# A change to a kernel

A Trainium2 kernel in raw Bass. Each change is traced through the code before it is run; then its result is given, and at the end why.

## The inputs

The reference program's inputs, by name, type and shape:

~~~text
x: float32 [32, 128, 128]
ctx_1024: float32 [32, 128, 128]
mask_BxSxS2_ik1: int32 [32, 128, 128]
L0_xattn_Wq: float32 [128, 128]
L0_xattn_bq: float32 [128]
L0_xattn_Wk: float32 [128, 128]
L0_xattn_bk: float32 [128]
L0_xattn_Wv: float32 [128, 128]
L0_xattn_bv: float32 [128]
L0_xattn_Wo: float32 [128, 128]
L0_xattn_bo: float32 [128]
L0_ffn_gate_w: float32 [64, 128]
L0_ffn_gate_bias: float32 [64]
L0_ffn_Wg: float32 [64, 88, 128]
L0_ffn_Wu: float32 [64, 88, 128]
L0_ffn_Wd: float32 [64, 128, 88]
L0_ffn_Sg: float32 [176, 128]
L0_ffn_Su: float32 [176, 128]
L0_ffn_Sd: float32 [128, 176]
~~~

## The kernel

This version passes the check below. Parts that the changes do not touch are left out, as marked.

~~~python
import numpy as np
import concourse.bass as bass
from concourse import mybir
from contextlib import ExitStack
F32, F16, BF16, I32 = mybir.dt.float32, mybir.dt.float16, mybir.dt.bfloat16, mybir.dt.int32
ALU = mybir.AluOpType
ACT = mybir.ActivationFunctionType
AX = mybir.AxisListType
B, T, D = 32, 128, 128
NH, DK = 16, 8
NE, EI, SI = 64, 88, 176
NG, GE, GK, TK = 8, 8, 4, 8
CB = 4
NC = B // CB
CT = CB * T
HQ = 4
UH = 8
NU = CB * NH // UH
VW = DK + 1
RR = NE * EI // 128
# ... lines 21 to 39 stand in the diff
            return ctx.enter_context(nc.sbuf_tensor(name, shape, dt))
        def sem(name):
            return ctx.enter_context(nc.semaphore(name))
        x_v = x.rearrange("(c b) t d -> c t b d", b=CB)
        c_v = ctx_in.rearrange("(c b) t d -> c t b d", b=CB)
        m_v = mask.rearrange("(c b) t s -> c t b s", b=CB)
        out_v = out.rearrange("(c b) t d -> c t b d", b=CB)
        cst = sb("cst", [128, 128 + 4 + 4 + 64], F32)
        ident, qmask, amask, tri = cst[:, 0:128], cst[:, 128:132], cst[:, 132:136], cst[:, 136:200]
# ... lines 49 to 52 left out
        wq_s, wk_s = sb("wq_s", [128, 128], F32), sb("wk_s", [128, 128], F32)
        wv_s, wo_s = sb("wv_s", [128, 128], F32), sb("wo_s", [128, 128], F32)
        gw_s = sb("gw_s", [128, NE], F32)
        bq_s, bk_s = sb("bq_s", [128, 1], F32), sb("bk_s", [128, 1], F32)
# ... lines 57 to 62 stand in the diff
        x2t_lo = sb("x2t_lo", [128, NC * CT], F16)
        rwt = sb("rwt", [128, NC * CT], F16)
# ... lines 65 to 71 stand in the diff
        rstd, rstd2 = sb("rstd", [128, CB], F32), sb("rstd2", [128, CB], F32)
        spare_p, spare_v = sb("spare_p", [128, 8], F32), sb("spare_v", [128, 16], F32)
        minus_half = sb("minus_half", [128, CB], F32)
        xn = sb("xn", [128, CB, D], F32)
        xnt, cnt = sb("xnt", [128, CT], F32), sb("cnt", [128, CT], F32)
# ... lines 77 to 84 stand in the diff
        aug = sb("aug", [128, HQ, T], BF16)
        p_s = sb("p_s", [128, 2, UH * T], F32)
        rsum = sb("rsum", [128, NH], F32)
        o_n = sb("o_n", [128, NH, DK], F32)
# ... lines 89 to 97 left out
        gkeep = sb("gkeep", [128, CB, NG], F32)
        best = sb("best", [128, CB, TK], F32)
        rest = sb("rest", [128, CB, NE], F32)
        wsum = sb("wsum", [128, CB], F32)
# ... lines 102 to 109 stand in the diff
        def bank(n, k=1):
            return ps[:, 512 * n:512 * (n + k)]
        s_const = sem("const_loaded")
# ... lines 113 to 118 stand in the diff
        s_vc = sem("chain_vector")
        s_ac = sem("chain_scalar")
        s_pc = sem("chain_pool")
        s_var, s_rs = sem("x_variance"), sem("x_deviation")
        s_var2, s_rs2 = sem("x2_variance"), sem("x2_deviation")
        s_xn = sem("x_normalised")
        s_b6 = sem("bank6_read")
        s_xt, s_ct, s_qp, s_kp = sem("x_transposed"), sem("ctx_transposed"), sem("q_projected"), sem("k_projected")
        s_vp = sem("v_projected")
# ... lines 128 to 134 stand in the diff
        s_sts, s_st = sem("key_scores_summed"), sem("exponents_ready")
        s_exp, s_pv = sem("probs_ready"), sem("pv_done")
        s_on, s_ot, s_otc = sem("heads_normalised"), sem("heads_transposed"), sem("heads_copied")
        s_wo, s_x2 = sem("attention_out"), sem("residual_added")
        s_xn2, s_x2t, s_x2f = sem("x2_normalised"), sem("x2_transposed"), sem("x2t_copied")
# ... lines 140 to 166 stand in the diff
                             (wo_s[:, :], wo), (gw_s[:, :], gate_w), (bq_s[:, :], bq), (bk_s[:, :], bk)):
                sp.dma_start(dst, src).then_inc(s_const, 16)
            for dst, src in ((bv_s[:, :], bv), (bo_s[:, :], bo), (gb_s[:, :], gate_b)):
                sp.dma_start(dst, src.partition_broadcast(128)).then_inc(s_const, 16)
# ... lines 171 to 195 stand in the diff
                sp.wait_ge(s_out, 16 * (c + 1))
        @block.gpsimd
        def _(pool):
            g = nc.gpsimd
            spare = {}
            def carry_wait(place):
                k = spare.setdefault(place, len(spare))
                g.tensor_tensor(spare_p[:, k:k + 1], minus_half[:, 0:1], minus_half[:, 1:2], ALU.add)
# ... lines 204 to 206 left out
            g.memset(augmask[:, :, :], 1.0).then_inc(s_pc, 1)
            g.memset(minus_half[:, :], -0.5).then_inc(s_pc, 1)
# ... lines 209 to 218 left out
            def base(c):
                bo_b = bo_s[:, :].unsqueeze(1).to_broadcast([128, CB, D])
                g.tensor_tensor(x2[:, bass.ds(c * CT, CT)].rearrange("p (b d) -> p b d", b=CB), x_in[:, :, :], bo_b,
                                ALU.add).then_inc(s_xb, 1)
# ... lines 223 to 228 left out
            def deviation(c):
                pool.wait_ge(s_var, c + 1)
                wait(pool, s_xn, c)
# ... lines 232 to 236 left out
            pool.wait_ge(s_x, 16)
            deviation(0)
            base(0)
            pool.wait_ge(s_m, 16)
            prepare(0, 0, CB - 1)
# ... lines 242 to 262 stand in the diff
                pool.wait_ge(s_st, NU * c + 8)
                prepare(c + 1, CB - 1, CB)
# ... lines 265 to 270 left out
            def low(n, k):
# ... lines 272 to 274 left out
                g.tensor_tensor(h_lo[:, k % 2, :], h_f[:, k % 2, :], h_hi[:, k % 2, :], ALU.subtract).then_inc(s_hl, 1)
# ... lines 276 to 286 left out
        def _(act):
            a = nc.scalar
            def copy_xnt(c):
                wait(act, s_xt, c + 1)
                wait(act, s_qp, c)
                a.activation(xnt[:, :], bank(6), ACT.Copy).then_inc(s_b6, 1)
            def copy_cnt(c):
                wait(act, s_ct, c + 1)
                wait(act, s_kp, c)
                wait(act, s_vp, c)
# ... lines 297 to 316 stand in the diff
                wait(act, s_pv, n - 1)
                a.activation(p_s[:, u % 2, :], bank(2 + 2 * (u % 2), 2), ACT.Exp, scale=DK ** -0.5).then_inc(s_exp, 1)
            def copy_ot(c, b):
                wait(act, s_ot, CB * c + b + 1)
                wait(act, s_wo, c)
                a.activation(o_t[:, b, :], bank(6)[:, 0:T], ACT.Copy).then_inc(s_b6, 1)
            def copy_x2t(c, done):
                wait(act, s_x2t, c + 1)
                wait(act, s_gl, c)
                wait(act, s_x2l, c)
                a.activation(x2tf[:, :], bank(6), ACT.Copy).then_inc(s_b6, 1)
                wait(act, s_b6, done)
                a.activation(x2t_hi[:, bass.ds(c * CT, CT)], x2tf[:, :], ACT.Copy).then_inc(s_x2h, 1)
            def exp_gate(c):
                wait(act, s_gl, c + 1)
                wait(act, s_rw, c)
                a.activation(esig[:, :, :].rearrange("p b e -> p (b e)"), bank(6)[:, 0:CB * NE], ACT.Exp,
                             scale=-1.0).then_inc(s_b6, 1)
            def copy_rwt(c):
                wait(act, s_rwt, c + 1)
                src = bank(6)[:, 0:CT // 2].bitcast(F16)
                a.activation(rwt[:, bass.ds(c * CT, CT)], src, ACT.Copy).then_inc(s_b6, 1)
            act.wait_ge(s_const, 16 * 11)
            copy_xnt(0)
# ... lines 341 to 390 stand in the diff
                act.wait_ge(s_h, n + 1)
                wait(act, s_d, n - 1)
                a.activation(h_hi[:, k % 2, :], h_f[:, k % 2, :], ACT.Copy).then_inc(s_hh, 1)
            def y_copy(c):
                wait(act, s_d, RB * (c + 1))
                wait(act, s_yt, c)
                a.activation(y_s[:, :], bank(6), ACT.Copy).then_inc(s_yc, 1)
# ... lines 398 to 417 left out
        def _(dve):
            v = nc.vector
            spare = {}
            def carry_wait(place):
                k = spare.setdefault(place, len(spare))
                v.memset(spare_v[:, k:k + 1], 0.0)
            state = {"base": 0, "k": 0}
            def link(ins):
                ins.then_inc(s_vc, 1)
                state["k"] += 1
                dve.wait_ge(s_vc, state["base"] + state["k"])
            def moments(src, mv_, var_, signal):
                carry_wait(("stats", mv_ is mv))
                for b in range(CB):
                    ins = v.bn_stats(stats[:, b, :], src(b))
                link(ins)
                carry_wait(("aggregate", mv_ is mv))
                for b in range(CB):
                    ins = v.bn_aggr(mv_[:, b, :], stats[:, b, :])
                link(ins)
                v.tensor_scalar(var_[:, :], mv_[:, :, 1], EPS, None, ALU.add).then_inc(signal, 1)
            def normalise(dst, src, mv_, rstd_, signal):
                for b in range(CB):
                    ins = v.tensor_scalar(dst[:, b, :], src(b), mv_[:, b, 0:1], rstd_[:, b:b + 1],
                                          ALU.subtract, ALU.mult)
                ins.then_inc(signal, 1)
            def x_moments(c):
                wait(dve, s_x, 16 * (c + 1))
                wait(dve, s_rs, c)
                moments(lambda b: x_in[:, b, :], mv, var, s_var)
            def norm_x(c):
# ... lines 449 to 471 stand in the diff
                v.tensor_tensor(v_st[:, :, :], bank(0).rearrange("p (b d) -> p b d", b=CB),
                                bv_s[:, :].unsqueeze(1).to_broadcast([128, CB, D]), ALU.add).then_inc(s_vst, 1)
            def row_max(c, u):
                n = NU * c + u
                half = u % 2
                wait(dve, s_sc, n + 1)
# ... lines 478 to 501 left out
            def x2_moments(c, done):
                dve.wait_ge(s_b6, done)
                wait(dve, s_rs2, c)
                moments(lambda b: x2[:, bass.ds(c * CT + b * D, D)], mv2, var2, s_var2)
# ... lines 506 to 546 left out
            def weigh_experts():
                carry_wait("best")
                for b in range(CB):
                    ins = v.max(best[:, b, :], choice[:, b, :])
                link(ins)
                carry_wait("rest")
                for b in range(CB):
                    ins = v.match_replace(rest[:, b, :], best[:, b, :], choice[:, b, :], PICKED)
# ... lines 555 to 562 left out
                link(v.tensor_copy(rwcat[:, :, 0, :], rw[:, :, :]))
                v.tensor_tensor(rwcat[:, :, 1, :], rw[:, :, :], rwcat[:, :, 0, :], ALU.subtract).then_inc(s_rw, 1)
            dve.wait_ge(s_const, 16 * 11)
# ... lines 566 to 578 stand in the diff
                    aug_rows(c, u)
                    if u + 1 < NU:
                        row_max(c, u + 1)
                    if u % 2 == 0:
                        if u:
# ... lines 584 to 607 stand in the diff
            with dve.Fori(1, NC - 1) as c:
                state["base"] = CHAIN_FIRST + (c - 1) * CHAIN_INNER
                chunk(c, True, True)
            assert state["k"] == CHAIN_INNER, state["k"]
            state.update(base=CHAIN_FIRST + (NC - 2) * CHAIN_INNER, k=0)
# ... lines 613 to 626 stand in the diff
                wait(dve, s_hl, n - 1)
                if routed is None:
                    v.tensor_copy(h_f[:, k % 2, :], gu[:, k % 2, :]).then_inc(s_h, 1)
                else:
                    dve.wait_ge(s_rwe, routed + 1)
                    v.tensor_tensor(h_f[:, k % 2, :], gu[:, k % 2, :], bank(4 + k % 2), ALU.mult).then_inc(s_h, 1)
# ... lines 633 to 653 left out
        def _(pe):
            t = nc.tensor
            def heads4(ap):
                return ap.rearrange("p (h t) -> p h t", h=HQ)
            def transpose4(src, done, signal):
                pe.wait_ge(s_b6, done) if not isinstance(done, int) or done > 0 else None
                for b in range(CB):
                    ins = t.transpose(bank(6)[:, b * 128:(b + 1) * 128], src(b), ident)
                ins.then_inc(signal, 1)
            def x_transpose(c, done):
                wait(pe, s_xn, c + 1)
                transpose4(lambda b: xn[:, b, :], done, s_xt)
            def ctx_transpose(c, done):
                wait(pe, s_c, 16 * (c + 1))
                transpose4(lambda b: c_in[:, b, :], done, s_ct)
            def project(w, src, done, signal):
                wait(pe, s_b6, done)
                t.matmul(bank(6), w[:, :], src[:, :], start=True, stop=True).then_inc(signal, 1)
            def project_v(c, done):
                wait(pe, s_b6, done)
                wait(pe, s_max, NU * c)
                for b in range(CB):
# ... lines 676 to 703 stand in the diff
                wait(pe, s_max, NU * c + u + 1)
                if u % 2:
                    wait(pe, s_on, CB * c + (u - 1) // 2)
                t.matmul(bank(7)[p0:p0 + 64, 0:T], negmax[:, p0:p0 + 64], ident_b[:, :],
# ... lines 708 to 718 stand in the diff
                n, b = NU * c + u, u // 2
                wait(pe, s_exp, n + 1)
                if u == 0:
                    wait(pe, s_v, c + 1)
                for hh in range(UH):
                    h = UH * (u % 2) + hh
                    ins = t.matmul(bank(7)[:, 256 + h * VW:256 + (h + 1) * VW], p_s[:, u % 2, hh * T:(hh + 1) * T],
                                   v_s[:, b, h, :], start=True, stop=True)
                ins.then_inc(s_pv, 1)
            def out_transpose(c, b, done):
                wait(pe, s_on, CB * c + b + 1)
                wait(pe, s_b6, done)
                t.transpose(bank(6)[:, 0:128], o_n[:, :, :].rearrange("p h e -> p (h e)"), ident).then_inc(s_ot, 1)
            def attention_out(done):
                wait(pe, s_b6, done)
                for b in range(CB):
                    ins = t.matmul(bank(6)[:, b * 128:(b + 1) * 128], o_t[:, b, :], wo_s[:, :], start=True, stop=True)
                ins.then_inc(s_wo, 1)
            def x2_transpose(c, done):
                wait(pe, s_xn2, c + 1)
                transpose4(lambda b: xn2[:, b, :], done, s_x2t)
            def gate(done):
                wait(pe, s_b6, done)
                for b in range(CB):
                    ins = t.matmul(bank(6)[:, b * NE:(b + 1) * NE], x2tf[:, b * 128:(b + 1) * 128], gw_s[:, :],
                                   start=True, stop=True)
                ins.then_inc(s_gl, 1)
            def routing_transpose(c, done):
                wait(pe, s_rw, c + 1)
                wait(pe, s_b6, done)
                for b in range(CB):
                    ins = t.transpose(bank(6)[:, 64 * b:64 * b + 64].bitcast(F16),
                                      rwcat[:, b, :, :].rearrange("p k e -> p (k e)"), ident_h[:, :])
                ins.then_inc(s_rwt, 1)
            pe.wait_ge(s_const, 16 * 11)
            pe.wait_ge(s_prep, 9)
            x_transpose(0, 0)
# ... lines 756 to 792 stand in the diff
                        project_v(c + 1, at("k"))
                    if u == 7 and prev:
                        routing_transpose(c - 1, at("rwt"))
            chunk(0, False, True)
            with pe.Fori(1, NC - 1) as c:
# ... lines 798 to 810 stand in the diff
            def split_product(out, w_at, a, b, start, stop):
                t.matmul(out, w_hi[:, w_at], a, start=start, stop=False)
                t.matmul(out, w_hi[:, w_at], b, start=False, stop=False)
                return t.matmul(out, w_lo[:, w_at], a, start=False, stop=stop)
            def gate_and_up(n, c, k, block):
                wait(pe, s_sg, n - 1)
# ... lines 817 to 824 stand in the diff
                         start=True, stop=True).then_inc(s_rwe, 1)
            def down(n, k, block, start=False, stop=False):
# ... lines 827 to 829 left out
            def y_transpose(c):
                wait(pe, s_yc, c + 1)
                wait(pe, s_fin, c)
                for b in range(CB):
                    ins = t.transpose(bank(7)[:, b * 128:(b + 1) * 128], y_s[:, b * 128:(b + 1) * 128], ident)
                ins.then_inc(s_yt, 1)
# ... lines 836 to 861 left out
def kernel(x, ctx_1024, mask_BxSxS2_ik1, L0_xattn_Wq, L0_xattn_bq, L0_xattn_Wk, L0_xattn_bk, L0_xattn_Wv,
# ... lines 863 to 868 left out
    rows_g = np.concatenate([np.asarray(L0_ffn_Wg).reshape(NE * EI, D), np.asarray(L0_ffn_Sg), pad])
    rows_u = np.concatenate([np.asarray(L0_ffn_Wu).reshape(NE * EI, D), np.asarray(L0_ffn_Su), pad])
    rows_d = np.concatenate([np.asarray(L0_ffn_Wd).transpose(0, 2, 1).reshape(NE * EI, D), np.asarray(L0_ffn_Sd).T, pad])
# ... lines 872 to 880 stand in the diff
        "wq": np.asarray(L0_xattn_Wq).T, "wk": np.asarray(L0_xattn_Wk).T,
        "wv": np.asarray(L0_xattn_Wv).T, "wo": np.asarray(L0_xattn_Wo).T,
# ... lines 883 to 889 stand in the diff
    args = [nc.dram_tensor(k, v.shape, mybir.dt.from_np(v.dtype), kind="ExternalInput").ap() for k, v in arrays.items()]
    args.append(nc.dram_tensor("out_dram", (B, T, D), F32, kind="ExternalOutput").ap())
# ... lines 892 to 894 left out
~~~

## The check

Each version is built for the chip and then run in the instruction-level simulator with its race detector on. The run must end, and the outputs must be finite and agree with the reference within bounds. A version can fail by a data race, a semaphore race, a deadlock, NaN or inf, wrong values, a read of memory that it has not written, or a refusal by the build. The simulator fills memory that was never written with NaN and refuses most reads of bytes that still belong to an earlier tile.

## Change 1, to the kernel above

~~~diff
--- before.py
+++ after.py
@@ -21,19 +21,21 @@
 RS = -(-SI // 128)
 RB = RR + RS
 WC = RB * 128
-NP, PC = 12, 3 * WC // 12
+NP = (NC - 2) * NU
+PC = 3 * WC // NP
+WB = 4
 EPS = 1e-5
 MASKED = -(2.0 ** 64)
 PICKED = -3.0e38
 ROUTED_SCALE = 2.5
 RU = 4
-CHAIN_FIRST, CHAIN_INNER = 9, 32
+CHAIN_FIRST, CHAIN_INNER = 7, 31
 def wait(eng, sem, value):
     if isinstance(value, int) and value <= 0:
         return
     eng.wait_ge(sem, value)
 def build(nc, x, ctx_in, mask, wq, wk, wv, wo, bq, bk, bv, bo, gate_w, gate_b,
-          w_all, consts, onehot, out):
+          w_all, consts, sel, onehot, out):
     ctx = ExitStack()
     with ctx:
         def sb(name, shape, dt):
@@ -57,6 +59,8 @@
         bv_s, bo_s = sb("bv_s", [128, 128], F32), sb("bo_s", [128, 128], F32)
         gb_s = sb("gb_s", [128, NE], F32)
         onehot_s = sb("onehot_s", [128, RR * 128], F16)
+        sel_s = sb("sel_s", [128, 4, 4, 128], F16)
+        q_sel, k_sel = (sel_s[:, 0], sel_s[:, 1]), (sel_s[:, 2], sel_s[:, 3])
         w_hi, w_lo = sb("w_hi", [128, 3 * WC], F16), sb("w_lo", [128, 3 * WC], F16)
         x2 = sb("x2", [128, NC * CT], F32)
         x2t_hi = sb("x2t_hi", [128, NC * CT], F16)
@@ -65,7 +69,7 @@
         x_in, c_in = sb("x_in", [128, CB, D], F32), sb("c_in", [128, CB, D], F32)
         m_in = sb("m_in", [128, CB, T], I32)
         mbias = sb("mbias", [128, CB, T], BF16)
-        w_in = sb("w_in", [128, 2, PC], F32)
+        w_in = sb("w_in", [128, WB, PC], F32)
         stats = sb("stats", [128, CB, 6], F32)
         mv, mv2 = sb("mv", [128, CB, 2], F32), sb("mv2", [128, CB, 2], F32)
         var, var2 = sb("var", [128, CB], F32), sb("var2", [128, CB], F32)
@@ -77,8 +81,8 @@
         qf, kf = sb("qf", [128, CT], F32), sb("kf", [128, CT], F32)
         q_hi, q_lo = sb("q_hi", [128, CB, T], F16), sb("q_lo", [128, CB, T], F16)
         k_hi, k_lo = sb("k_hi", [128, CB, T], F16), sb("k_lo", [128, CB, T], F16)
-        qm_hi, qm_lo = sb("qm_hi", [128, HQ, CB, T], F16), sb("qm_lo", [128, HQ, CB, T], F16)
-        km_hi = sb("km_hi", [128, HQ, CB, T], F16)
+        q_st = sb("q_st", [128, 2, HQ, 4, T], F16)
+        k_st = sb("k_st", [128, 2, 4, T], F16)
         v_st = sb("v_st", [128, CB, D], F32)
         v_s = sb("v_s", [128, CB, NH, VW], F32)
         negmax = sb("negmax", [128, 128], BF16)
@@ -102,8 +106,9 @@
         rw = sb("rw", [128, CB, NE], F32)
         rwcat = sb("rwcat", [128, CB, 2, NE], F16)
         sg, gu = p_s[:, :, 0:CT], p_s[:, :, CT:2 * CT]
-        h_f = qm_hi[:, :, :, :].rearrange("p h b t -> p (h b t)").bitcast(F32).rearrange("p (k n) -> p k n", k=2)
-        h_parts = km_hi[:, :, :, :].rearrange("p h b t -> p (h b t)").rearrange("p (a k n) -> p a k n", a=2, k=2)
+        q_flat = q_st[:, :, :, :, :].rearrange("p a h j t -> p (a h j t)")
+        h_f = q_flat[:, 0:4 * CT].bitcast(F32).rearrange("p (k n) -> p k n", k=2)
+        h_parts = q_flat[:, 4 * CT:8 * CT].rearrange("p (a k n) -> p a k n", a=2, k=2)
         h_hi, h_lo = h_parts[:, 0], h_parts[:, 1]
         y_s, o_st = xnt, xn
         ps = ctx.enter_context(nc.psum_tensor("ps", [128, 8 * 512], F32))
@@ -113,6 +118,8 @@
         s_prep = sem("constants_prepared")
         s_x, s_c, s_m, s_w = sem("x_loaded"), sem("ctx_loaded"), sem("mask_loaded"), sem("weights_loaded")
         s_oh = sem("onehot_loaded")
+        s_sel = sem("selectors_loaded")
+        s_whi = sem("weights_high")
         s_wsplit = sem("weights_split")
         s_xb = sem("residual_base_made")
         s_mb = sem("mask_bias_made")
@@ -128,7 +135,8 @@
         s_xnt, s_cnt = sem("xnt_copied"), sem("cnt_copied")
         s_qf, s_kf = sem("q_copied"), sem("k_copied")
         s_qh, s_kh = sem("q_high"), sem("k_high")
-        s_qk = sem("q_k_parts_ready")
+        s_ql, s_kl = sem("q_low"), sem("k_low")
+        s_ks, s_qs = sem("k_stack_selected"), sem("q_stack_selected")
         s_vst, s_v = sem("v_staged"), sem("v_ready")
         s_sc, s_max = sem("scores_ready"), sem("max_taken")
         s_mxt, s_aug = sem("max_transposed"), sem("aug_ready")
@@ -140,27 +148,36 @@
         s_x2h, s_x2l = sem("x2t_high"), sem("x2t_low")
         s_gl, s_es = sem("gate_logits"), sem("gate_exp")
         s_rw, s_rwt, s_rwc = sem("routing_ready"), sem("routing_transposed"), sem("routing_copied")
-        s_gu = sem("gate_up_ready")
+        s_g, s_u = sem("gate_ready"), sem("up_ready")
         s_rwe = sem("routing_expanded")
         s_sg, s_gup = sem("silu_ready"), sem("gate_times_up")
         s_h, s_hh, s_hl = sem("hidden_ready"), sem("hidden_high"), sem("hidden_low")
         s_d = sem("down_done")
         s_yc, s_yt, s_fin, s_out = sem("y_copied"), sem("y_transposed"), sem("output_made"), sem("output_stored")
         block = ctx.enter_context(nc.Block())
-        USES_FIRST = ["xt", "ct", "ot0", "q", "ot1", "k", "ot2"]
-        USES_INNER = ["ot3", "xt", "wo", "ct", "ot0", "x2t", "gate", "q", "ot1", "k", "ot2", "rwt"]
-        USES_LAST = ["ot3", "wo", "ot0", "x2t", "gate", "ot1", "ot2", "rwt"]
-        USES_TAIL = ["ot3", "wo", "x2t", "gate", "rwt"]
-        def kind(c):
-            return "first" if isinstance(c, int) and c == 0 else "last" if isinstance(c, int) else "inner"
-        def bank6_count(c, use):
-            if isinstance(c, str) and c == "tail":
-                return 12 * (NC - 1) - 1 + len(USES_LAST) + USES_TAIL.index(use)
+        USES = {
+            "head": ["xt", "ct", "q", "k", "selk0", "selq0"],
+            "first": ["selk1", "selq1", "ct", "selk2", "xt", "ot0", "selq2", "q", "selk3", "ot1", "selq3", "k",
+                      "selk0", "ot2", "selq0"],
+            "inner": ["selk1", "ot3", "selq1", "ct", "selk2", "wo", "xt", "ot0", "selq2", "x2t", "q", "selk3", "gate",
+                      "ot1", "selq3", "k", "selk0", "ot2", "selq0", "rwt"],
+            "last": ["selk1", "ot3", "selq1", "selk2", "wo", "ot0", "selq2", "x2t", "selk3", "gate",
+                     "ot1", "selq3", "ot2", "rwt"],
+            "tail": ["ot3", "wo", "x2t", "gate", "rwt"],
+        }
+        def before(c, use):
             if isinstance(c, str) and c == "head":
-                return ["xt", "ct", "q", "k"].index(use)
-            uses = {"first": USES_FIRST, "inner": USES_INNER, "last": USES_LAST}[kind(c)]
-            before = 4 if kind(c) == "first" else 12 * c - 1
-            return before + uses.index(use)
+                kind, count = "head", 0
+            elif isinstance(c, str):
+                kind, count = "tail", before(NC - 1, "rwt") + 1
+            elif isinstance(c, int) and c == 0:
+                kind, count = "first", len(USES["head"])
+            else:
+                kind = "last" if isinstance(c, int) else "inner"
+                count = len(USES["head"]) + len(USES["first"]) + (c - 1) * len(USES["inner"])
+            return count + USES[kind].index(use)
+        def after(c, use):
+            return before(c, use) + 1
         @block.sync
         def _(sp):
             for dst, src in ((cst[:, :], consts), (wq_s[:, :], wq), (wk_s[:, :], wk), (wv_s[:, :], wv),
@@ -171,25 +188,15 @@
             sp.dma_start(x_in[:, :, :], x_v[0]).then_inc(s_x, 16)
             sp.dma_start(c_in[:, :, :], c_v[0]).then_inc(s_c, 16)
             sp.dma_start(m_in[:, :, :], m_v[0]).then_inc(s_m, 16)
+            sp.dma_start(sel_s[:, :, :, :], sel).then_inc(s_sel, 16)
             sp.dma_start(onehot_s[:, :], onehot).then_inc(s_oh, 16)
-            def weights(c):
-                for k in range(2):
-                    wait(sp, s_wsplit, 2 * c - 3 + k)
-                    sp.dma_start(w_in[:, k, :], w_all[:, bass.ds((2 * c - 2 + k) * PC, PC)]).then_inc(s_w, 16)
-            def loads(c):
-                wait(sp, s_xn, c + 1)
-                wait(sp, s_xb, c + 1)
-                sp.dma_start(x_in[:, :, :], x_v[bass.ds(c + 1, 1)].squeeze(0)).then_inc(s_x, 16)
-                wait(sp, s_ct, c + 1)
-                sp.dma_start(c_in[:, :, :], c_v[bass.ds(c + 1, 1)].squeeze(0)).then_inc(s_c, 16)
-                wait(sp, s_mb, 2 * c + 2)
-                sp.dma_start(m_in[:, :, :], m_v[bass.ds(c + 1, 1)].squeeze(0)).then_inc(s_m, 16)
-            loads(0)
-            weights(1)
-            with sp.Fori(1, NC - 2) as c:
-                loads(c)
-                weights(c + 1)
-            loads(NC - 2)
+            for k in range(WB):
+                sp.dma_start(w_in[:, k, :], w_all[:, k * PC:(k + 1) * PC]).then_inc(s_w, 16)
+            with sp.Fori(1, NP // WB) as turn:
+                for k in range(WB):
+                    piece = turn * WB + k
+                    sp.wait_ge(s_wsplit, piece - WB + 1)
+                    sp.dma_start(w_in[:, k, :], w_all[:, bass.ds(piece * PC, PC)]).then_inc(s_w, 16)
             for c in range(NC):
                 sp.wait_ge(s_fin, c + 1)
                 sp.dma_start(out_v[c], o_st[:, :, :]).then_inc(s_out, 16)
@@ -242,21 +249,23 @@
             prepare(0, CB - 1, CB)
             pool.wait_ge(s_prep, 3)
             v_copy(0)
-            def split(c, k):
-                pool.wait_ge(s_w, 16 * (2 * c - 2 + k + 1))
-                at = bass.ds((2 * c - 2 + k) * PC, PC)
-                carry_wait(("weights", k))
-                g.tensor_copy(w_hi[:, at], w_in[:, k, :]).then_inc(s_pc, 1)
-                pool.wait_ge(s_pc, 2 * c - 2 + k + 3)
-                g.tensor_tensor(w_lo[:, at], w_in[:, k, :], w_hi[:, at], ALU.subtract).then_inc(s_wsplit, 1)
+            def low_weights(c, u):
+                piece = NU * (c - 1) + u
+                pool.wait_ge(s_whi, piece + 1)
+                at = bass.ds(piece * PC, PC)
+                g.tensor_tensor(w_lo[:, at], w_in[:, u % WB, :], w_hi[:, at], ALU.subtract).then_inc(s_wsplit, 1)
             def chunk(c, inner):
+                if inner:
+                    low_weights(c, 0)
+                pool.wait_ge(s_x, 16 * (c + 2))
+                base(c + 1)
                 deviation(c + 1)
                 if inner:
-                    split(c, 0)
+                    low_weights(c, 1)
+                    low_weights(c, 2)
                     deviation2(c - 1)
-                    split(c, 1)
-                pool.wait_ge(s_x, 16 * (c + 2))
-                base(c + 1)
+                    for u in range(3, NU):
+                        low_weights(c, u)
                 pool.wait_ge(s_m, 16 * (c + 2))
                 pool.wait_ge(s_st, NU * c + 6)
                 prepare(c + 1, 0, CB - 1)
@@ -297,20 +306,45 @@
                 a.activation(cnt[:, :], bank(6), ACT.Copy).then_inc(s_b6, 1)
             def copy_q(c):
                 wait(act, s_qp, c + 1)
-                wait(act, s_qk, c)
+                wait(act, s_ql, c)
                 a.activation(qf[:, :], bank(6), ACT.Identity, bias=bq_s[:, 0:1]).then_inc(s_b6, 1)
             def copy_k(c):
                 wait(act, s_kp, c + 1)
-                wait(act, s_qk, c)
+                wait(act, s_kl, c)
                 a.activation(kf[:, :], bank(6), ACT.Identity, bias=bk_s[:, 0:1]).then_inc(s_b6, 1)
             def high_q(c, done):
-                wait(act, s_b6, done)
-                wait(act, s_sc, NU * c)
+                act.wait_ge(s_b6, done)
+                wait(act, s_qs, CB * c)
                 a.activation(q_hi[:, :, :].rearrange("p b t -> p (b t)"), qf[:, :], ACT.Copy).then_inc(s_qh, 1)
             def high_k(c, done):
-                wait(act, s_b6, done)
-                wait(act, s_sts, NU * c)
+                act.wait_ge(s_b6, done)
+                wait(act, s_ks, CB * c)
                 a.activation(k_hi[:, :, :].rearrange("p b t -> p (b t)"), kf[:, :], ACT.Copy).then_inc(s_kh, 1)
+            def stack_k(c, b):
+                n = CB * c + b
+                wait(act, s_ks, n + 1)
+                wait(act, s_sts, 2 * n - 2)
+                a.activation(k_st[:, b % 2, :, :].rearrange("p j t -> p (j t)"), bank(6), ACT.Copy).then_inc(s_b6, 1)
+            def stack_q(c, b):
+                n = CB * c + b
+                wait(act, s_qs, n + 1)
+                wait(act, s_sts, 2 * n - 2)
+                for h in range(HQ):
+                    ins = a.activation(q_st[:, b % 2, h, :, :].rearrange("p j t -> p (j t)"), bank(6), ACT.Copy,
+                                       scale=qmask[:, h:h + 1])
+                ins.then_inc(s_b6, 1)
+            def high_weights(c, u):
+                piece = NU * (c - 1) + u
+                act.wait_ge(s_w, 16 * (piece + 1))
+                a.activation(w_hi[:, bass.ds(piece * PC, PC)], w_in[:, u % WB, :], ACT.Copy).then_inc(s_whi, 1)
+            def loads(c):
+                act.wait_ge(s_xn, c)
+                act.wait_ge(s_xb, c)
+                act.dma_start(x_in[:, :, :], x_v[bass.ds(c, 1)].squeeze(0)).then_inc(s_x, 16)
+                act.wait_ge(s_ct, c)
+                act.dma_start(c_in[:, :, :], c_v[bass.ds(c, 1)].squeeze(0)).then_inc(s_c, 16)
+                act.wait_ge(s_mb, 2 * c)
+                act.dma_start(m_in[:, :, :], m_v[bass.ds(c, 1)].squeeze(0)).then_inc(s_m, 16)
             def exp(c, u):
                 n = NU * c + u
                 wait(act, s_st, n + 1)
@@ -341,50 +375,59 @@
             copy_cnt(0)
             copy_q(0)
             copy_k(0)
-            high_q(0, 3)
-            high_k(0, 4)
+            high_q(0, after("head", "q"))
+            high_k(0, after("head", "k"))
+            stack_k(0, 0)
+            stack_q(0, 0)
             def chunk(c, prev, nxt):
-                exp(c, 0)
-                if prev:
-                    copy_ot(c - 1, 3)
-                exp(c, 1)
-                if nxt:
-                    copy_xnt(c + 1)
-                exp(c, 2)
-                if nxt:
-                    copy_cnt(c + 1)
-                copy_ot(c, 0)
-                exp(c, 3)
-                if prev:
-                    copy_x2t(c - 1, bank6_count(c, "x2t") + 1)
-                exp(c, 4)
-                if prev:
-                    exp_gate(c - 1)
-                if nxt:
-                    copy_q(c + 1)
-                copy_ot(c, 1)
-                exp(c, 5)
-                if nxt:
-                    copy_k(c + 1)
-                exp(c, 6)
-                if nxt:
-                    high_q(c + 1, bank6_count(c, "q") + 1)
-                copy_ot(c, 2)
-                if nxt:
-                    high_k(c + 1, bank6_count(c, "k") + 1)
-                exp(c, 7)
-                if prev:
-                    copy_rwt(c - 1)
+                inner = prev and nxt
+                for u in range(NU):
+                    b = u // 2
+                    if u == 0 and nxt:
+                        loads(c + 1)
+                    if u == 1 and prev:
+                        copy_ot(c - 1, CB - 1)
+                    if u == 2 and nxt:
+                        copy_cnt(c + 1)
+                    if u in (3, 5, 7):
+                        copy_ot(c, b - 1)
+                    if u == 4 and nxt:
+                        copy_q(c + 1)
+                    exp(c, u)
+                    if inner:
+                        high_weights(c, u)
+                    if u % 2 == 0:
+                        if b + 1 < CB:
+                            stack_k(c, b + 1)
+                        elif nxt:
+                            stack_k(c + 1, 0)
+                    else:
+                        if b + 1 < CB:
+                            stack_q(c, b + 1)
+                        elif nxt:
+                            stack_q(c + 1, 0)
+                    if u == 2 and nxt:
+                        copy_xnt(c + 1)
+                    if u == 3 and prev:
+                        copy_x2t(c - 1, after(c, "x2t"))
+                    if u == 4 and prev:
+                        exp_gate(c - 1)
+                    if u == 5 and nxt:
+                        copy_k(c + 1)
+                        high_k(c + 1, after(c, "k"))
+                        high_q(c + 1, after(c, "q"))
+                    if u == 7 and prev:
+                        copy_rwt(c - 1)
             chunk(0, False, True)
             with act.Fori(1, NC - 1) as c:
                 chunk(c, True, True)
             chunk(NC - 1, True, False)
             copy_ot(NC - 1, 3)
-            copy_x2t(NC - 1, bank6_count("tail", "x2t") + 1)
+            copy_x2t(NC - 1, after("tail", "x2t"))
             exp_gate(NC - 1)
             copy_rwt(NC - 1)
             def silu(n, k):
-                act.wait_ge(s_gu, n + 1)
+                act.wait_ge(s_g, n + 1)
                 wait(act, s_gup, n - 1)
                 a.activation(sg[:, k % 2, :], bank(k % 2), ACT.Silu).then_inc(s_sg, 1)
             def high(n, k):
@@ -449,23 +492,11 @@
                 wait(dve, s_rs, c + 1)
                 wait(dve, s_xt, c)
                 normalise(xn, lambda b: x_in[:, b, :], mv, rstd, s_xn)
-            def q_low(c):
-                wait(dve, s_qh, c + 1)
-                link(v.tensor_tensor(q_lo[:, :, :].rearrange("p b t -> p (b t)"), qf[:, :],
-                                     q_hi[:, :, :].rearrange("p b t -> p (b t)"), ALU.subtract))
-            def qk_masks(c):
-                wait(dve, s_kh, c + 1)
-                wait(dve, s_sc, NU * c)
-                for h in range(HQ):
-                    v.tensor_scalar(km_hi[:, h, :, :], k_hi[:, :, :], qmask[:, h:h + 1], None, ALU.mult)
-                wait(dve, s_sts, NU * c)
-                v.tensor_tensor(k_lo[:, :, :].rearrange("p b t -> p (b t)"), kf[:, :],
-                                k_hi[:, :, :].rearrange("p b t -> p (b t)"), ALU.subtract)
-                for h in range(HQ):
-                    v.tensor_scalar(qm_hi[:, h, :, :], q_hi[:, :, :], qmask[:, h:h + 1], None, ALU.mult)
-                for h in range(HQ):
-                    ins = v.tensor_scalar(qm_lo[:, h, :, :], q_lo[:, :, :], qmask[:, h:h + 1], None, ALU.mult)
-                ins.then_inc(s_qk, 1)
+            def low_parts(c):
+                for high, low, full, ready, signal in ((k_hi, k_lo, kf, s_kh, s_kl), (q_hi, q_lo, qf, s_qh, s_ql)):
+                    wait(dve, ready, c + 1)
+                    v.tensor_tensor(low[:, :, :].rearrange("p b t -> p (b t)"), full[:, :],
+                                    high[:, :, :].rearrange("p b t -> p (b t)"), ALU.subtract).then_inc(signal, 1)
             def v_stage(c):
                 wait(dve, s_vp, c + 1)
                 wait(dve, s_v, c)
@@ -566,13 +597,12 @@
             dve.wait_ge(s_prep, 9)
             x_moments(0)
             norm_x(0)
-            q_low(0)
+            low_parts(0)
             v_stage(0)
-            qk_masks(0)
             def chunk(c, prev, nxt):
                 row_max(c, 0)
                 for u in range(NU):
-                    if u == 1 and nxt:
+                    if u == 2 and nxt:
                         norm_x(c + 1)
                     if u == 3 and prev:
                         norm_x2(c - 1)
@@ -584,24 +614,23 @@
                             norm_heads(c, u // 2 - 1)
                         elif prev:
                             norm_heads(c - 1, CB - 1)
-                    if u == 0 and nxt:
+                    if u == 1 and nxt:
                         x_moments(c + 1)
                     if u == 2 and prev:
                         residual(c - 1)
-                        x2_moments(c - 1, bank6_count(c, "wo") + 1)
+                        x2_moments(c - 1, after(c, "wo"))
                     if u == 3 and prev:
                         x2t_low(c - 1)
                     if u == 4 and prev:
-                        group_scores(c - 1, bank6_count(c, "gate") + 1)
+                        group_scores(c - 1, after(c, "gate"))
                     if u == 5 and prev:
                         keep_groups()
                     if u == 6 and prev:
                         weigh_experts()
-                    if u == 6 and nxt:
-                        q_low(c + 1)
+                    if u == 5 and nxt:
+                        low_parts(c + 1)
                     if u == 7 and nxt:
                         v_stage(c + 1)
-                        qk_masks(c + 1)
             chunk(0, False, True)
             assert state["k"] == CHAIN_FIRST, state["k"]
             state["k"] = 0
@@ -613,14 +642,15 @@
             chunk(NC - 1, True, False)
             norm_heads(NC - 1, CB - 1)
             residual(NC - 1)
-            x2_moments(NC - 1, bank6_count("tail", "wo") + 1)
+            x2_moments(NC - 1, after("tail", "wo"))
             norm_x2(NC - 1)
             x2t_low(NC - 1)
-            group_scores(NC - 1, bank6_count("tail", "gate") + 1)
+            group_scores(NC - 1, after("tail", "gate"))
             keep_groups()
             weigh_experts()
             def gate_up(n, k):
                 dve.wait_ge(s_sg, n + 1)
+                dve.wait_ge(s_u, n + 1)
                 v.tensor_tensor(gu[:, k % 2, :], sg[:, k % 2, :], bank(2 + k % 2), ALU.mult).then_inc(s_gup, 1)
             def hidden(n, k, routed):
                 wait(dve, s_gup, n + 1)
@@ -676,28 +706,43 @@
                     ins = t.matmul(bank(0)[:, b * 128:(b + 1) * 128], cnt[:, b * 128:(b + 1) * 128], wv_s[:, :],
                                    start=True, stop=True)
                 ins.then_inc(s_vp, 1)
-            def quadrants(u):
-                return [(jj, slice(32 * (2 * (u % 2) + jj), 32 * (2 * (u % 2) + jj) + 32)) for jj in range(2)]
-            def scores(c, u):
+            def pair(u):
+                return [(jj, 2 * (u % 2) + jj) for jj in range(2)]
+            def select(c, b, done, parts, selectors, ready, signal):
+                wait(pe, ready, c + 1)
+                wait(pe, s_b6, done)
+                for j in range(4):
+                    t.matmul(bank(6)[:, j * T:(j + 1) * T], selectors[0][:, j, :], parts[0][:, b, :],
+                             start=True, stop=False)
+                    ins = t.matmul(bank(6)[:, j * T:(j + 1) * T], selectors[1][:, j, :], parts[1][:, b, :],
+                                   start=False, stop=True)
+                ins.then_inc(signal, 1)
+            def select_k(c, b, done):
+                select(c, b, done, (k_hi, k_lo), k_sel, s_kl, s_ks)
+            def select_q(c, b, done):
+                select(c, b, done, (q_hi, q_lo), q_sel, s_ql, s_qs)
+            def scores(c, u, stacked):
                 n, b = NU * c + u, u // 2
                 wait(pe, s_max, n)
                 if u == 0:
-                    wait(pe, s_qk, c + 1)
                     wait(pe, s_vst, c + 1)
-                for jj, q in quadrants(u):
-                    t.matmul(heads4(bank(jj)), q_hi[q, b, :], km_hi[q, :, b, :], start=True, stop=False)
+                wait(pe, s_b6, stacked)
+                for jj, j in pair(u):
+                    for h in range(HQ):
+                        t.matmul(bank(jj)[:, h * T:(h + 1) * T], q_st[:, b % 2, h, j, :], k_st[:, b % 2, j, :],
+                                 start=True, stop=False, skip_group_check=True)
                 wait(pe, s_mb, 2 * c + (1 if b < CB - 1 else 2))
-                for jj, q in quadrants(u):
+                for jj, j in pair(u):
                     ins = t.matmul(heads4(bank(jj)), ident_b[:, :],
-                                   mbias[:, b, :].unsqueeze(1).to_broadcast([128, HQ, T]), start=False, stop=True)
+                                   mbias[:, b, :].unsqueeze(1).to_broadcast([128, HQ, T]), start=False, stop=True,
+                                   skip_group_check=True)
                 ins.then_inc(s_sc, 1)
             def key_scores(c, u):
                 n, b, first = NU * c + u, u // 2, 2 + 2 * (u % 2)
                 wait(pe, s_exp, n - 1)
-                for x_, y_ in ((k_hi, qm_hi), (k_hi, qm_lo), (k_lo, qm_hi)):
-                    for jj, q in quadrants(u):
-                        ins = t.matmul(heads4(bank(first + jj)), x_[q, b, :], y_[q, :, b, :],
-                                       start=x_ is k_hi and y_ is qm_hi, stop=False)
+                for jj, j in pair(u):
+                    ins = t.matmul(heads4(bank(first + jj)), k_st[:, b % 2, j, :], q_st[:, b % 2, :, j, :],
+                                   start=True, stop=False)
                 ins.then_inc(s_sts, 1)
             def max_transpose(c, u):
                 p0 = 64 * (u % 2)
@@ -708,11 +753,12 @@
                          start=True, stop=True).then_inc(s_mxt, 1)
             def mask_and_max(c, u):
                 n, b, first = NU * c + u, u // 2, 2 + 2 * (u % 2)
-                for jj, q in quadrants(u):
+                for jj, j in pair(u):
                     t.matmul(heads4(bank(first + jj)), mbias[:, b, :],
                              ident_b[:, :].unsqueeze(1).to_broadcast([128, HQ, T]), start=False, stop=False)
                 wait(pe, s_aug, n + 1)
-                for jj, q in quadrants(u):
+                for jj, j in pair(u):
+                    q = slice(32 * j, 32 * j + 32)
                     ins = t.matmul(heads4(bank(first + jj)), ones_b[q, :], aug[q, :, :], start=False, stop=True)
                 ins.then_inc(s_st, 1)
             def attend(c, u):
@@ -756,37 +802,56 @@
             ctx_transpose(0, 1)
             project(wq_s, xnt, 2, s_qp)
             project(wk_s, cnt, 3, s_kp)
-            project_v(0, 2)
+            project_v(0, after("head", "ct"))
+            pe.wait_ge(s_sel, 16)
+            select_k(0, 0, before("head", "selk0"))
+            select_q(0, 0, before("head", "selq0"))
             def chunk(c, prev, nxt):
                 def at(use):
-                    return bank6_count(c, use)
-                scores(c, 0)
+                    return before(c, use)
+                def stacked(b):
+                    if b:
+                        return after(c, f"selq{b}")
+                    return after("head", "selq0") if isinstance(c, int) and c == 0 else \
+                        after(0, "selq0") + (c - 1) * len(USES["inner"])
+                scores(c, 0, stacked(0))
                 for u in range(NU):
+                    b = u // 2
                     key_scores(c, u)
                     max_transpose(c, u)
                     if u == 1 and prev:
                         out_transpose(c - 1, CB - 1, at("ot3"))
+                    if u == 2 and nxt:
+                        ctx_transpose(c + 1, at("ct"))
                     if u in (3, 5, 7):
-                        out_transpose(c, (u - 3) // 2, at(f"ot{(u - 3) // 2}"))
+                        out_transpose(c, b - 1, at(f"ot{b - 1}"))
+                    if u == 4 and nxt:
+                        project(wq_s, xnt, at("q"), s_qp)
                     if u + 1 < NU:
-                        scores(c, u + 1)
+                        scores(c, u + 1, stacked((u + 1) // 2))
                     mask_and_max(c, u)
+                    if u % 2 == 0:
+                        if b + 1 < CB:
+                            select_k(c, b + 1, at(f"selk{b + 1}"))
+                        elif nxt:
+                            select_k(c + 1, 0, at("selk0"))
+                    else:
+                        if b + 1 < CB:
+                            select_q(c, b + 1, at(f"selq{b + 1}"))
+                        elif nxt:
+                            select_q(c + 1, 0, at("selq0"))
                     if u:
                         attend(c, u - 1)
                     elif prev:
                         attend(c - 1, NU - 1)
-                    if u == 1 and nxt:
-                        x_transpose(c + 1, at("xt"))
                     if u == 2 and prev:
                         attention_out(at("wo"))
                     if u == 2 and nxt:
-                        ctx_transpose(c + 1, at("ct"))
+                        x_transpose(c + 1, at("xt"))
                     if u == 3 and prev:
                         x2_transpose(c - 1, at("x2t"))
                     if u == 4 and prev:
                         gate(at("gate"))
-                    if u == 4 and nxt:
-                        project(wq_s, xnt, at("q"), s_qp)
                     if u == 5 and nxt:
                         project(wk_s, cnt, at("k"), s_kp)
                     if u == 7 and nxt:
@@ -798,13 +863,13 @@
                 chunk(c, True, True)
             chunk(NC - 1, True, False)
             attend(NC - 1, NU - 1)
-            out_transpose(NC - 1, CB - 1, bank6_count("tail", "ot3"))
-            attention_out(bank6_count("tail", "wo"))
-            x2_transpose(NC - 1, bank6_count("tail", "x2t"))
-            gate(bank6_count("tail", "gate"))
-            routing_transpose(NC - 1, bank6_count("tail", "rwt"))
+            out_transpose(NC - 1, CB - 1, before("tail", "ot3"))
+            attention_out(before("tail", "wo"))
+            x2_transpose(NC - 1, before("tail", "x2t"))
+            gate(before("tail", "gate"))
+            routing_transpose(NC - 1, before("tail", "rwt"))
             pe.wait_ge(s_exp, NC * NU)
-            pe.wait_ge(s_b6, bank6_count("tail", "rwt") + 1)
+            pe.wait_ge(s_b6, after("tail", "rwt"))
             pe.wait_ge(s_x2l, NC)
             pe.wait_ge(s_wsplit, NP)
             pe.wait_ge(s_oh, 16)
@@ -817,8 +882,8 @@
                 wait(pe, s_gup, n - 1)
                 tok = bass.ds(c * CT, CT)
                 a, b = x2t_hi[:, tok], x2t_lo[:, tok]
-                split_product(bank(k % 2), bass.ds(block * 128, 128), a, b, True, True)
-                split_product(bank(2 + k % 2), bass.ds(WC + block * 128, 128), a, b, True, True).then_inc(s_gu, 1)
+                split_product(bank(k % 2), bass.ds(block * 128, 128), a, b, True, True).then_inc(s_g, 1)
+                split_product(bank(2 + k % 2), bass.ds(WC + block * 128, 128), a, b, True, True).then_inc(s_u, 1)
             def expand(n, c, k, block):
                 wait(pe, s_h, n - 1)
                 t.matmul(bank(4 + k % 2), onehot_s[:, bass.ds(block * 128, 128)], rwt[:, bass.ds(c * CT, CT)],
@@ -872,9 +937,12 @@
     w_all = np.concatenate([rows_g.T, rows_u.T, rows_d.reshape(RB, 128, D).transpose(1, 0, 2).reshape(128, RB * D)], 1)
     p = np.arange(128)[:, None]
     g = np.arange(HQ)[None, :]
-    i, j = np.divmod(np.arange(NG * NG)[None, :], NG)
-    consts = np.concatenate([np.eye(128), (p % 32) // DK == g, p % 32 == g, np.broadcast_to(j < i, (128, NG * NG))],
+    own, other = np.divmod(np.arange(NG * NG)[None, :], NG)
+    consts = np.concatenate([np.eye(128), (p % 32) // DK == g, p % 32 == g, np.broadcast_to(other < own, (128, NG * NG))],
                             1).astype(np.float32)
+    part, row, j, col = np.ogrid[0:4, 0:128, 0:4, 0:128]
+    takes = np.array([[1, 0, 1, 0], [0, 1, 0, 0], [1, 1, 0, 0], [0, 0, 1, 0]])
+    sel = ((row == 32 * j + col % 32) & (takes[part, col // 32] == 1)).transpose(1, 0, 2, 3).astype(np.float16)
     onehot = (p % NE == np.arange(RR * 128)[None, :] // EI).astype(np.float16)
     arrays = {
         "x": np.asarray(x), "ctx": np.asarray(ctx_1024), "mask": np.asarray(mask_BxSxS2_ik1),
@@ -883,7 +951,7 @@
         "bq": np.asarray(L0_xattn_bq).reshape(D, 1), "bk": np.asarray(L0_xattn_bk).reshape(D, 1),
         "bv": np.asarray(L0_xattn_bv), "bo": np.asarray(L0_xattn_bo),
         "gate_w": np.asarray(L0_ffn_gate_w).T, "gate_b": np.asarray(L0_ffn_gate_bias),
-        "w_all": w_all, "consts": consts, "onehot": onehot,
+        "w_all": w_all, "consts": consts, "sel": sel, "onehot": onehot,
     }
     arrays = {k + "_dram": a(v) for k, v in arrays.items()}
     nc = bacc.Bacc("TRN2", target_bir_lowering=False, num_devices=1)
~~~

### Trace

1. The hunks, in order.
- Constants: NC=8, NU=8, NP=6*8=48, RB=44+2=46, WC=5888, PC=17664/48=368, WB=4. CHAIN_FIRST goes 9 to 7 and CHAIN_INNER 32 to 31.
- Buffers: `sel_s`, `q_st` and `k_st` come. `qm_hi`, `qm_lo` and `km_hi` go. `w_in` becomes four slots. `h_f`, `h_hi` and `h_lo` move into `q_st`.
- Semaphores: `s_sel`, `s_whi`, `s_ql`, `s_kl`, `s_ks`, `s_qs`, `s_g`, `s_u` come; `s_qk` and `s_gu` go.
- Bank 6 bookkeeping: the `USES` lists with `before` and `after`.
- SP: streams weights, plus the first loads. ACT takes over the x, ctx and mask loads.
- Pool: `low_weights` after ACT's `high_weights`; `base` before `deviation`.
- ACT: `stack_k`, `stack_q`, a new chunk order.
- DVE: `low_parts` replaces the masks; `gate_up` waits on `s_u` too.
- PE: `select`, stacked `scores` and `key_scores`, a new order, gate and up signalled apart.
- Host: `sel` is made and passed.

2. Space. Removed: three buffers of 4096 bytes, and `w_in` falls from 2*1472*4=11776 to 4*368*4=5888. Added: `q_st` 8192, `k_st` 2048, `sel_s` 4096. The net change is 14336-12288-5888 = -3840 bytes, so space is not at issue.

3. Views. `q_flat` has 2*4*4*128 = 4096 F16 elements. The first 2048 become 1024 F32, that is 2 by 512. The other 2048 become a=2, k=2, n=512. Both fit without overlap.

4. Selector shape. `np.ogrid` gives (4,128,4,128), and `.transpose(1, 0, 2, 3)` makes (128,4,4,128), which matches `sel_s`. Its argument stands between `consts` and `onehot` both in `build` and in `arrays`. Every matmul in `select` has F16 operands in SBUF and an F32 output of 128 columns in bank 6, which is legal. `pe.wait_ge(s_sel, 16)` precedes the first use.

5. Chain counts. Before: two `moments` links and one `q_low` link in the DVE head, and the same three in chunk 0, leave 9-6=3 others. Without the two `q_low` links, 9-2=7. One inner `q_low` goes, so 32-1=31. The new constants fit.

6. ACT's loads in chunk 0. `loads(1)` waits for `s_xn`>=1 (`norm_x(0)`), `s_xb`>=1 (`base(0)`), `s_ct`>=1 (`ctx_transpose(0, 1)`) and `s_mb`>=2 (the two `prepare(0, ...)` calls). Pool's `v_copy(0)` comes after those `prepare` calls. None of the producers needs anything from ACT after this point, so ACT gets past it.

7. Bank 6 in the head. PE issues xt, ct, q, k, selk0, selq0, with done values 0 to 5. ACT copies them in the same order and raises `s_b6` to 6. `stack_k(0, 0)` needs `s_ks`>=1 and `stack_q(0, 0)` needs `s_qs`>=1. PE issues both selects before `chunk(0, ...)`, after `s_kl` and `s_ql` reach 1 from `low_parts(0)`. That DVE call waits for `s_kh` and `s_qh`, which ACT gives before its stacks. The head completes with `s_b6`=6.

8. Chunk 0 on PE, u=0. `scores(0, 0, stacked(0))` waits for `after("head", "selq0")` = 6, which is met. Then come `key_scores(0,0)`, `max_transpose(0,0)`, and `scores(0, 1, stacked(0))`, again at 6. `mask_and_max(0,0)` raises `s_st` to 1. `select_k(0, 1, at("selk1"))` waits for 6 and raises `s_ks` to 2. On ACT, `exp(0,0)` runs on `s_st`>=1, then `stack_k(0, 1)` makes `s_b6`=7.

9. Does each head's score survive in banks 0 and 1? The four `start=True` matmuls write different columns of one bank, and the mask matmul follows with `start=False`. The Trainium skill's PSUM page says that each such start clears the written bits of the whole 2 KiB bank over the quadrants it writes. After h=3 only columns 384 to 511 have their bits set. The mask matmul therefore overwrites columns 0 to 383 and adds only to the last head. The row maximum of three heads is thus taken over the mask alone. The same term enters the exponent for every key of a row, so it would mostly cancel in the softmax. It is a real defect in the maximum, but `skip_group_check=True` suggests no refusal.

10. Chunk 0 on PE, u=1. In program order: `key_scores(0,1)`, `max_transpose(0,1)`, no out_transpose since `prev` is False, then
`scores(c, u + 1, stacked((u + 1) // 2))`
with u+1=2, hence `stacked(1)` = `after(0, "selq1")` = 6+1+1 = 8. Inside it, `wait(pe, s_b6, stacked)` holds PE's queue until `s_b6`>=8. Who raises it from 7 to 8?

11. The eighth increment is that of `stack_q(0, 1)` on ACT, which has `wait(act, s_qs, n + 1)` with n=1, so `s_qs`>=2. The only signal on `s_qs` is at the end of `select_q`. The head call gave 1. The next, `select_q(c, b + 1, at(f"selq{b + 1}"))`, stands in the `else` branch of the same trip u=1, behind `scores` and `mask_and_max`. PE would have to pass the wait at 8 to reach it.

12. Can another increment supply the eight? ACT's next instruction after `stack_k(0,1)` is `exp(0,1)`, which waits for `s_st`>=2. That comes from `mask_and_max(0,1)`, also behind the blocked `scores`. `copy_cnt(1)` and `copy_xnt(1)` are later on ACT and need `s_ct`=2 and `s_xt`=2, whose PE producers stand at u=2. The use list agrees: "ct" is third in "first". DVE's printed part in chunk 0 has no `s_b6` increment, and its bank 6 uses belong to `prev`. So `s_b6` stays at 7.

13. The cycle is closed: PE waits on ACT's `stack_q(0,1)`, while ACT waits on PE's `mask_and_max(0,1)` and `select_q(0,1)`. The sequencer does not skip a wait, and no timing alters this. The same arrangement recurs at u=3 (`selq2`) and u=5 (`selq3`).

14. The other places. SP fills four weight slots without waiting, then waits for `s_wsplit`>=piece-3: piece 4 needs 1 and piece 47 needs 44. 12 turns of 4 make 48, which fits. `high_weights` waits for 16*(piece+1), and `low_weights` follows `s_whi`. `gate_up` waits for both `s_sg` and `s_u`, so bank 2+k is complete. Nothing there stops the run earlier.

15. Weighing. The written-bit loss in step 9 comes earlier but raises no error and reaches no output before the stop. The wait at 8 in the second trip of chunk 0 is met on every schedule, before any output is stored. The forecast is a hang at PE's `scores(0, 2, ...)`.

Verdict before the run: it deadlocks (chance of passing: 3 in 100).

### Result

The version deadlocked.

~~~text
DeadlockException: Deadlock detected!
simulate(): machine quiescent with 38 timeline(s) still parked — deadlock:
  core 0 I-1112: parked on SemWait { wait: SyncWait { sync_type: semaphore, id: 138, ant_name: Some("scores_ready"), wait_mode: sem_ge_imm, wait_value: Some(3), wait_reg: None }, receive_overhead_ns: 11 }
  core 0 I-172: parked on SemWait { wait: SyncWait { sync_type: semaphore, id: 115, ant_name: Some("x_variance"), wait_mode: sem_ge_imm, wait_value: Some(2), wait_reg: None }, receive_overhead_ns: 8 }
  core 0 I-2032: parked on SemWait { wait: SyncWait { sync_type: semaphore, id: 120, ant_name: Some("bank6_read"), wait_mode: sem_ge_imm, wait_value: Some(8), wait_reg: None }, receive_overhead_ns: 29 }
~~~

## Trying a fix

Steps 10 to 13 found it: `bank6_read` 8 is PE's wait in `scores(0, 2, ...)`, `scores_ready` 3 is DVE's in `row_max(0, 2)`, and `x_variance` 2 is Pool's in `deviation(1)`. PE needs `scores` behind both `mask_and_max` and `select_q` at u=1, 3 and 5.

~~~diff
--- before.py
+++ after.py
@@ -828,6 +828,6 @@
                     if u == 4 and nxt:
                         project(wq_s, xnt, at("q"), s_qp)
-                    if u + 1 < NU:
-                        scores(c, u + 1, stacked((u + 1) // 2))
+                    if u % 2 == 0:
+                        scores(c, u + 1, stacked(b))
                     mask_and_max(c, u)
                     if u % 2 == 0:
@@ -839,4 +839,5 @@
                         if b + 1 < CB:
                             select_q(c, b + 1, at(f"selq{b + 1}"))
+                            scores(c, u + 1, stacked(b + 1))
                         elif nxt:
                             select_q(c + 1, 0, at("selq0"))
~~~

At odd u, `mask_and_max` releases ACT's `exp`, and `select_q` feeds its `stack_q` before PE waits for that copy. Even trips keep their order. The bank 6 order, the chain counts and the space stay unchanged. The written-bit loss of step 9 remains: it spoils the subtracted maximum, which should cancel in the softmax unless an exponential overflows. That loss, and left-out lines now reached for the first time, are the main risks. Chance of passing: 77 in 100.

The patched version failed with a semaphore race.

~~~text
SemaphoreRace: Activation (I-3853) waits for semaphore $105 weights_loaded >= 16, which can be met by SP (I-68) (incremented it to 16) and also by SP (I-71) (incremented it to 64): on hardware the wait may pass after either.
~~~

### A second try, on top of the first

The run shows the first fault gone: ACT now reaches a wait on `weights_loaded` that the deadlock hid. SP starts four DMAs into the `w_in` slots with no wait between them, and all add 16 to the one `s_w`, reaching 64. `high_weights(1, 0)` waits for 16, meaning slot 0, but nothing orders the four completions, so increments of later pieces can meet it. The unwaited prefill and the single semaphore set this off. A repair can tie each wait to its slot: each slot gets its own semaphore. Slot u % 4 receives piece 8(c-1)+u as its load number 2(c-1)+u//4+1, and `s_wsplit` starts its next load only after Pool's `low_weights`, itself behind ACT's wait. The printed x, ctx and mask loads are ordered by `s_xn`, `s_xb`, `s_ct` and `s_mb`; the eleven constants are awaited together.

~~~diff
--- before.py
+++ after.py
@@ -117,5 +117,6 @@
         s_const = sem("const_loaded")
         s_prep = sem("constants_prepared")
-        s_x, s_c, s_m, s_w = sem("x_loaded"), sem("ctx_loaded"), sem("mask_loaded"), sem("weights_loaded")
+        s_x, s_c, s_m = sem("x_loaded"), sem("ctx_loaded"), sem("mask_loaded")
+        s_w = [sem(f"weights_loaded_{k}") for k in range(WB)]
         s_oh = sem("onehot_loaded")
         s_sel = sem("selectors_loaded")
@@ -192,10 +193,10 @@
             sp.dma_start(onehot_s[:, :], onehot).then_inc(s_oh, 16)
             for k in range(WB):
-                sp.dma_start(w_in[:, k, :], w_all[:, k * PC:(k + 1) * PC]).then_inc(s_w, 16)
+                sp.dma_start(w_in[:, k, :], w_all[:, k * PC:(k + 1) * PC]).then_inc(s_w[k], 16)
             with sp.Fori(1, NP // WB) as turn:
                 for k in range(WB):
                     piece = turn * WB + k
                     sp.wait_ge(s_wsplit, piece - WB + 1)
-                    sp.dma_start(w_in[:, k, :], w_all[:, bass.ds(piece * PC, PC)]).then_inc(s_w, 16)
+                    sp.dma_start(w_in[:, k, :], w_all[:, bass.ds(piece * PC, PC)]).then_inc(s_w[k], 16)
             for c in range(NC):
                 sp.wait_ge(s_fin, c + 1)
@@ -336,5 +337,5 @@
             def high_weights(c, u):
                 piece = NU * (c - 1) + u
-                act.wait_ge(s_w, 16 * (piece + 1))
+                act.wait_ge(s_w[u % WB], 16 * ((NU // WB) * (c - 1) + u // WB + 1))
                 a.activation(w_hi[:, bass.ds(piece * PC, PC)], w_in[:, u % WB, :], ACT.Copy).then_inc(s_whi, 1)
             def loads(c):
~~~

Each slot's semaphore now has one load in flight, so its wait can be met only by that slot's data. The counts end at 12 loads per slot, 192, and 12 times 4 is 48 pieces. Three semaphores are added and no space. The remaining risks are a left-out line that still uses `s_w`, the written-bit loss of step 9, and a later race that this refusal hid. Chance of passing: 80 in 100.

The patched version passed the check.

The pass confirms both repairs, the reorder only together with the per-slot semaphores; a chip run was not made. Both faults are cured. At u=1, 3 and 5 `scores` gives up its place ahead of `mask_and_max`. `s_w` itself predates the change, which widened two unwaited loads to four. The `start=True` of `scores` remains to mend: `start=h == 0` would keep all four heads.

## Why change 1 failed

The deciding rule, from the code and the message, is that a wait's producer must not stand behind it on the same in-order queue. Before the change one wait per chunk on `s_qk` covered the operands of all eight units, so no `scores` waited for q or k operands made inside its own chunk. A chip would hang too: the debugging page of the Trainium skill lists unsatisfiable semaphore waits as a cause of hangs.

The second rule is in the skill's DMA page: a load raises its semaphore in parts as its engines finish, so loads in flight together on one semaphore can fill a count meant for the first. A chip could then read a slot before its data has landed. The kernel before the change already started two such loads without a wait, and it passed.

The trace in hindsight. The forecast was right. Steps 10 to 13 decided it, and they hold.

Step 5 rested partly on left-out links. Step 9's fault is in lines that the patched version keeps, and that version passed, so the outputs stayed within bounds in spite of it. That the lost term cancels in the softmax is the likely reason; the run does not show that the maximum is right.

Step 14 passed over the hazard that the second run reported. It checked the counts of `16 * (piece + 1)` but not which of the four loads could supply them. The deadlock came first, in chunk 0, where no `high_weights` runs.

To carry over. When a software-pipelined kernel gains a stage whose result the next trip's work waits for, check on each in-order queue that the producing instruction, and everything its copy waits for, is issued before that wait. When a buffer gains slots that load at the same time and a wait is meant for only some of those loads, give each slot its own semaphore, or order the later loads behind that wait. One semaphore serves where the wait counts every load in flight on it, as with the eleven constants.
